# A change to a kernel

A Trainium2 kernel in raw Bass. Each change is traced through the code before it is run; then its result is given, and at the end why.

## The inputs

From the reference program:

~~~python
kernel_name = 'mk_perceiver_d1_seqx_r8_464c55'
~~~

The reference program's inputs, by name, type and shape:

~~~text
x: float32 [2, 32, 512]
ctx_4096: float32 [2, 512, 512]
L0_xattn_W_lin1: float32 [64, 256]
L0_xattn_b_lin1: float32 [64]
L0_xattn_W_lin2: float32 [64, 256]
L0_xattn_b_lin2: float32 [64]
L0_xattn_W_conv1: float32 [32, 64]
L0_xattn_W_conv2: float32 [64, 64]
L0_xattn_W_conv3: float32 [32, 128]
L0_attn_up_w: float32 [128, 512]
L0_attn_gate_w: float32 [128, 512]
L0_attn_local_point: float32 [128]
L0_attn_local_approx_output: float32 [512, 128]
L0_attn_fuse_weight: float32 [512, 128, 6]
L0_attn_discount_factor: float32 [6]
L0_attn_ffn_gate_w: float32 [1248, 512]
L0_attn_ffn_up_w: float32 [1248, 512]
L0_attn_ffn_down_w: float32 [512, 1248]
L0_ffn_weight: float32 [512, 512]
L0_ffn_lora_A: float32 [8, 512, 16]
L0_ffn_lora_B: float32 [8, 16, 512]
L0_ffn_gw1: float32 [32, 512]
L0_ffn_gb1: float32 [32]
L0_ffn_ln_gamma: float32 [32]
L0_ffn_ln_beta: float32 [32]
L0_ffn_gw2: float32 [8, 32]
L0_ffn_gb2: float32 [8]
~~~

## The kernel

This version passes the check below. Parts that the changes do not touch are left out, as marked.

~~~python
import concourse.bass as bass
from concourse import mybir
from contextlib import ExitStack
F32 = mybir.dt.float32
F16 = mybir.dt.float16
BF16 = mybir.dt.bfloat16
I32 = mybir.dt.int32
ALU = mybir.AluOpType
ACT = mybir.ActivationFunctionType
AX = mybir.AxisListType.X
P = 128
B, C, N = 2, 32, 512
K = 10
LEFT = K // 2
M = 4
BITS = 10
NK = N // P
PB = 3
SLOT = 32
BLOCKS = 43
PIECES = 4
PTS = BLOCKS * PB
PTS_LAST = N - (PIECES - 1) * PTS
COLS = BLOCKS * SLOT
NC = BLOCKS * K
STEPS = 2 * B * PIECES
PERMS = ([2, 0, 3, 1], [1, 3, 0, 2])
THIRDS = [(0, 16), (16, 16), (32, 11)]
FSW = LEFT + PIECES * PTS + K
OUT_CH = [C, 2 * C]
QBUF = 5
LINE = list(range(B * PIECES)) + [None] * 2 + list(range(B * PIECES, 2 * B * PIECES))
RANKS_LATER = [[0, 2, 4, 6, 8, 10], [1, 3, 5], [7, 12, 9, 14], [11, 13, 15]]
LATER_ORDER = sum(RANKS_LATER, [])
TAIL_AT = [LINE.index(PIECES * i + PIECES - 1) + 4 for i in range(2 * B)]
HALF_AT = [LINE.index(PIECES * i + 1) + 4 for i in range(B, 2 * B)]
CONV3_AT = LINE.index(2 * B * PIECES - 1) + 1
ROWS_AT = CONV3_AT + 2
FEATURES_AT = [1] + [t + 1 for t in TAIL_AT[:B]]
LAST_STEP = TAIL_AT[-1]
WINDOWS_AT = [[g for g in range(2, STEPS)
               if max(LINE.index(g) - (2 if g % PIECES else 1), 0 if g < PIECES else FEATURES_AT[g // PIECES - 1]) == t]
              for t in range(LAST_STEP + 1)]
def piece_at(t):
    return LINE[t] if 0 <= t < len(LINE) else None
def pieces_up_to(t):
    return sum(g is not None for g in LINE[:max(t + 1, 0)])
def fresh(t):
    ahead = piece_at(t + 1)
    return t in FEATURES_AT and ahead is not None and ahead == PIECES * (1 + FEATURES_AT.index(t))
def value_chunks(g):
    first = B * PIECES
    return 3 * min(g, first) + 6 * max(0, g - first)
F = 1248
FCH = [(i * P, min(P, F - i * P)) for i in range((F + P - 1) // P)]
NF = len(FCH)
FBANKS = [(0, 512, 0), (512, 512, 4), (1024, F - 1024, 8)]
S = 128
G = 6
E = 8
R = 16
T = B * C
CAP = int(3.0 * T / E)
EPS = 1e-5
SCALE = float(1.0 / 32 ** 0.5)
CONST_WIDTHS = [("own", PB), ("i10", K), ("negblk", P), ("posblk", P), ("eps", 1), ("nhalf", 1), ("point", 32),
                ("digit_w", 16), ("rep", P), ("mean0", P), ("mean1", P), ("ones", P), ("off", PB)]
CONST_AT = {name: (sum(w for _, w in CONST_WIDTHS[:i]), w) for i, (name, w) in enumerate(CONST_WIDTHS)}
CONST_W = sum(w for _, w in CONST_WIDTHS)
def gate_up(banks, j):
    n = FBANKS[j][1]
    if j == 2:
        return banks[6][0:T, 0:n], banks[6][0:T, n:2 * n]
    return banks[2 + 2 * j][0:T, 0:n], banks[3 + 2 * j][0:T, 0:n]
def perceiver_layer(nc, x, coords, consts, ident, wlin, wconv, blin, wc3, upgate, local, fuse, gate, up, ffn2a, ffn2b,
                    moe1, moe2, moe3, rowc, gw2, out):
    ctx = ExitStack()
    with ctx:
        def sb(name, shape, dt=F32):
            return ctx.enter_context(nc.sbuf_tensor(name, shape, dt))
        def sem(name):
            return ctx.enter_context(nc.semaphore(name))
        def view(t, p0, np_, off, dims):
            base = t[p0:p0 + np_, :]
            return bass.AP(base.tensor, base.offset + off, [list(base.ap[0])] + [list(d) for d in dims])
        cst = sb("cst", [P, CONST_W])
        def const(name):
            a, w = CONST_AT[name]
            return cst[:, a:a + w]
# ... lines 90 to 176 left out
        s_ps = ctx.enter_context(nc.psum_tensor("s_ps", [P, 3 * 512], F32))
        v_ps = ctx.enter_context(nc.psum_tensor("v_ps", [P, 2 * 512], F32))
        mt_ps = ctx.enter_context(nc.psum_tensor("mt_ps", [P, 512], F32))
        r_ps = ctx.enter_context(nc.psum_tensor("r_ps", [P, 512], F32))
        z_ps = ctx.enter_context(nc.psum_tensor("z_ps", [P, 512], F32))
        banks = [s_ps[:, 0:512], s_ps[:, 512:1024], s_ps[:, 1024:1536], v_ps[:, 0:512], v_ps[:, 512:1024],
                 mt_ps[:, :], r_ps[:, :], z_ps[:, :]]
        def later_bank_at(i):
            n = LATER_ORDER.index(i)
            return (0, 1, 2, 3, 4, 5)[n] if n < 6 else (3, 4, 5)[n % 3]
        def later_bank(i):
            return banks[later_bank_at(i)]
# ... lines 189 to 223 left out
        sorted_ready = sem("sorted_ready")
        fs_ready = sem("fs_ready")
        fold_ready = sem("fold_ready")
        fold_used = sem("fold_used")
# ... lines 228 to 234 left out
        mt_ready = sem("mt_ready")
        sub_ready = sem("sub_ready")
        exp_ready = sem("exp_ready")
        sum_ready = sem("sum_ready")
# ... lines 239 to 244 left out
        h_ready = sem("h_ready")
        hs_ready = sem("hs_ready")
        hs_used = sem("hs_used")
        gc_used = sem("gc_used")
# ... lines 249 to 285 left out
        def wait_features(eng, g):
            eng.wait_ge(fs_ready, 2 * (g // PIECES + 1))
            if g >= QBUF:
                eng.wait_ge(bd_act_ready, 2 * (g - QBUF + 1))
                eng.wait_ge(bd_dve_ready, 2 * (g - QBUF + 1))
                eng.wait_ge(v_ready, value_chunks(g - QBUF + 1))
        def windows_of(eng, g):
            lb, q = divmod(g, PIECES)
            b, first = lb % B, q * PTS
            near = view(fs, 0, P, b * FSW + first, [[PB, BLOCKS], [1, PB], [1, K]])
            mid = view(f4, 0, P, b * PIECES * PTS + first, [[PB, BLOCKS], [1, PB], [0, K]])
            dst = view(qc, 0, P, (g % QBUF) * COLS, [[SLOT, BLOCKS], [K, PB], [1, K]])
            return eng.tensor_tensor(dst, near, mid, ALU.subtract)
        def wait_windows(eng, g):
            lb, q = divmod(g, PIECES)
            if q:
                eng.wait_ge(q_ready, (PIECES - 1) * lb + q)
            else:
                eng.wait_ge(q_first_ready, lb + 1)
# ... lines 305 to 333 left out
        def _(pool):
            step = [0]
            def link(ins):
                step[0] += 1
                ins.then_inc(pool_step, 1)
                pool.wait_ge(pool_step, step[0])
# ... lines 340 to 352 left out
            def rstd(n, col, np_):
                pool.wait_ge(var_ready, n + 1)
                t, w = col
                link(pool.tensor_tensor(t, t, eps_of(np_, w), ALU.add))
                pool.tensor_tensor(t, t, half_of(np_, w), ALU.pow).then_inc(rstd_ready, 1)
            def eps_of(np_, w):
                return view(cst, 0, np_, CONST_AT["eps"][0], [[0, w]])
            def half_of(np_, w):
                return view(cst, 0, np_, CONST_AT["nhalf"][0], [[0, w]])
            def windows(g):
                wait_features(pool, g)
                windows_of(pool, g).then_inc(q_ready, 1)
            def spread_max(g):
                pool.wait_ge(max_ready, g + 1)
                if g >= 1:
                    pool.wait_ge(mt_ready, g)
                pool.tensor_tensor(view(md, 0, P, 0, [[K, BLOCKS], [1, K]]),
                                   view(mx, 0, P, 0, [[1, BLOCKS], [0, K]]),
                                   view(cst, 0, P, CONST_AT["i10"][0], [[0, BLOCKS], [1, K]]),
                                   ALU.mult).then_inc(md_ready, 1)
            rstd(0, (mv[0:C, 1:4:2], 2), C)
            pool.wait_ge(keys_ready, 1)
            for i in range(2 * M):
                at = CONST_AT["digit_w"][0] + (i % 2) * B * M + M + i // 2
                pool.tensor_scalar(lw[1][:, i * N:(i + 1) * N], src2, cst[:, at:at + 1], None, ALU.mult)\
                    .then_inc(late_weights_ready, 1)
            windows(1)
            for t in range(LAST_STEP + 1):
                if piece_at(t - 1) is not None:
                    spread_max(piece_at(t - 1))
                if t == ROWS_AT:
                    for i in range(2):
                        rstd(4 + i, (mv[0:C, 13:14], 1), C)
                if t in TAIL_AT:
                    rstd(6 if t == LAST_STEP else 1 + TAIL_AT.index(t), (mv[:, 3:4], 1), P)
                for g in WINDOWS_AT[t]:
                    if g % PIECES:
                        windows(g)
            for i in range(2):
                rstd(7 + i, (mv[0:C, 15:16], 1), C)
            rstd(9, (rst[:, 1:2], 1), T)
            rstd(10, (rst[:, 3:4], 1), T)
        @block.scalar
        def _(act):
            nc.scalar.preload_act_table_set("natural_log_exp_and_others")
            step = [0]
            def link(ins):
                step[0] += 1
                ins.then_inc(act_step, 1)
                act.wait_ge(act_step, step[0])
            counted = [0]
            def count_smaller(i, bank):
                n = counted[0]
                act.wait_ge(diff_a_ready, n + 1)
                if n >= 2:
                    act.wait_ge(counted_a, n - 1)
                act.activation(junk_sign[n % 2], bank, ACT.Sign, accum_out=sg[:, i:i + 1]).then_inc(counted_a, 1)
                counted[0] += 1
            def repeated_features(lb):
                b = lb % B
                act.wait_ge(rep_ready, lb + 1)
                if lb >= 2:
                    act.wait_ge(q_ready, (PIECES - 1) * (lb - 1))
                    act.wait_ge(q_first_ready, lb - 1)
                    act.wait_ge(centre_ready, lb - 1)
                at = b * PIECES * PTS
                act.activation(f4[:, at:at + N], r_ps[:, :], ACT.Copy).then_inc(rep_used, 1)
                link(act.activation(f16h[:], r_ps[:, :], ACT.Copy))
                act.activation(f16f[:, 0:N], f16h[:], ACT.Copy).then_inc(rep_used, 1)
            def sorted_features(lb):
                b = lb % B
                act.wait_ge(gathered, lb + 1)
                if lb == 0:
                    act.wait_ge(counted_a, 8 + len(RANKS_LATER[0]))
                act.activation(view(gs, 0, P, 0, [[P, NK], [1, M], [M, C]]),
                               view(z_ps, 0, P, 0, [[P, NK], [C, M], [1, C]]), ACT.Copy).then_inc(turned_ready, 1)
                act.wait_ge(sorted_ready, lb + 1)
                at = b * FSW
                act.activation(fs[:, at + LEFT:at + LEFT + N], z_ps[:, :], ACT.Copy).then_inc(fs_ready, 1)
                act.activation(fs[:, at + LEFT + N:at + FSW], view(z_ps, 0, P, N - 1, [[0, FSW - LEFT - N]]),
                               ACT.Copy).then_inc(fs_ready, 1)
            def centre_part(lb):
                b = lb % B
                act.wait_ge(centre_ready, lb + 1)
                if lb >= 2:
                    act.wait_ge(gc_used, lb - 1)
                w = 2 * PTS if lb >= B else PTS
                act.activation(gc[:, b * 2 * PTS:b * 2 * PTS + w], z_ps[:, 0:w], ACT.Copy).then_inc(gc_ready, 1)
            def front(g, h):
                wait_windows(act, g)
                if g >= 2:
                    act.wait_ge(s_ready, g - 1)
                act.activation(view(qbd, 32 * h, 32, (g % 2) * BLOCKS * P + 32 * h, [[P, BLOCKS], [1, SLOT]]),
                               view(qc, 32 * h, 32, (g % QBUF) * COLS, [[SLOT, BLOCKS], [1, SLOT]]),
                               ACT.Copy).then_inc(bd_act_ready, 1)
            def first_of_three(g):
                act.wait_ge(s_ready, g + 1)
                if g >= 2:
                    act.wait_ge(logit_ready, g - 1)
                o = CONST_AT["own"][0]
                act.activation(view(sc, 0, P, (g % 2) * NC, [[K, BLOCKS], [1, K]]),
                               view(s_ps, 0, P, 0, [[SLOT, BLOCKS], [1, K]]), ACT.Copy,
                               scale=cst[:, o:o + 1]).then_inc(part0_ready, 1)
            def exps(g):
                act.wait_ge(sub_ready, g + 1)
                if g >= 1:
                    act.wait_ge(sum_ready, g)
                act.activation(ex[:], sc[:, (g % 2) * NC:(g % 2) * NC + NC], ACT.Exp, scale=SCALE)\
                   .then_inc(exp_ready, 1)
            def logs(g):
                act.wait_ge(sum_ready, g + 1)
                if g >= 1:
                    act.wait_ge(logit_ready, g)
                act.activation(lr[:], r_ps[:, 0:NC], ACT.Ln).then_inc(log_ready, 1)
            def probabilities(g):
# ... lines 468 to 471 left out
                for j in range(PB):
                    act.activation(view(px, 0, P, (g % 2) * COLS + j * K, [[SLOT, BLOCKS], [1, K]]),
                                   view(pn, 0, P, 0, [[K, BLOCKS], [1, K]]), ACT.Exp,
                                   bias=cst[:, o + j:o + j + 1]).then_inc(spread_ready, 1)
            def evacuate(g, j):
                lb, q = divmod(g, PIECES)
                oc = OUT_CH[lb // B]
                side = P // oc
                t0, n = THIRDS[j]
                half = q // side if lb >= B else lb
                if lb >= B and q % side == 0 and j == 0:
                    act.wait_ge(hs_used, 2 * (lb - B) + 1 + half)
                p0 = oc * (q % side)
                act.wait_ge(h_ready, 3 * g + j + 1)
                o = half * PTS * K + t0 * PB * K
                act.activation(hs[p0:p0 + oc, o:o + n * PB * K], z_ps[p0:p0 + oc, 0:n * PB * K], ACT.Copy)\
                   .then_inc(hs_ready, 1)
            def rows_turned(b):
                act.wait_ge(xn_turned, b + 1)
                act.activation(xnT[:, :, b * C:b * C + C], view(banks[2], 0, P, b * C, [[T, NK], [1, C]]), ACT.Copy)\
                   .then_inc(xnT_ready, 1)
            for i in range(8):
                count_smaller(i, banks[2 * i % 8])
            act.wait_ge(pads_set, 11)
            repeated_features(0)
            for i in RANKS_LATER[0]:
                count_smaller(8 + i // 2, later_bank(i))
            sorted_features(0)
            centre_part(0)
            for i in RANKS_LATER[2]:
                if i % 2 == 0:
                    count_smaller(8 + i // 2, later_bank(i))
            for h in range(2):
                front(0, h)
            for t in range(LAST_STEP + 1):
                ahead, last, second, third = (piece_at(t + i) for i in (1, -1, -2, -3))
                feats = 1 + FEATURES_AT.index(t) if t in FEATURES_AT else None
                if feats and second is not None:
                    logs(second)
                if feats:
                    repeated_features(feats)
                if last is not None:
                    first_of_three(last)
                if not feats and second is not None:
                    logs(second)
                if not feats and third is not None:
                    evacuate(third, 0)
                    evacuate(third, 1)
                if second is not None:
                    probabilities(second)
                if ahead is not None and not fresh(t):
                    front(ahead, 0)
                if feats:
                    sorted_features(feats)
                if last is not None:
                    exps(last)
                if third is not None:
                    for j in range(0 if feats else 2, 3):
                        evacuate(third, j)
                if feats:
                    centre_part(feats)
                if ahead is not None and not fresh(t):
                    front(ahead, 1)
                if fresh(t):
                    for h in range(2):
                        front(ahead, h)
                if t == ROWS_AT:
                    rows_turned(0)
            rows_turned(1)
            act.wait_ge(ld_ffn, 80)
            act.activation(edf[:], local_sb[:, 1:1 + G], ACT.Exp, scale=-1.0).then_inc(edf_ready, 1)
            for j, (_, n, _) in enumerate(FBANKS):
                act.wait_ge(gu_ready, j + 1)
                if j >= 1:
                    act.wait_ge(gu_used, j)
                act.activation(sig[:, 0:n], gate_up(banks, j)[0], ACT.Exp, scale=-1.0).then_inc(gu_exp, 1)
            act.wait_ge(top_exp_in, 1)
            act.activation(mo[:, 200:201], mo[:, 199:200], ACT.Exp).then_inc(top_exp, 1)
        @block.vector
        def _(dve):
            step = [0]
            def link(ins):
                step[0] += 1
                ins.then_inc(dve_step, 1)
                dve.wait_ge(dve_step, step[0])
            def mark(ins):
                step[0] += 1
                ins.then_inc(dve_step, 1)
            def settle():
                dve.wait_ge(dve_step, step[0])
            v = dve
            norm = [0]
            def wait_rstd():
                norm[0] += 1
                dve.wait_ge(rstd_ready, norm[0])
# ... lines 567 to 569 left out
            link(v.tensor_reduce(hi, co_sb[:], AX, ALU.max))
            link(v.tensor_tensor(rng, hi, lo, ALU.subtract))
            link(v.tensor_scalar(rng, rng, 1e-6, None, ALU.add))
            link(v.reciprocal(rc, rng))
            link(v.tensor_scalar(sca, rc, float(2 ** BITS - 1), None, ALU.mult))
            v.tensor_scalar(co_sb[:], co_sb[:], lo, sca, ALU.subtract, ALU.mult).then_inc(scaled_co, 1)
            def ln_stats(src):
                for b in range(B):
                    link(v.bn_stats(bst[0:C, 6 * b:6 * b + 6], src[:, b, :]))
                    v.bn_aggr(mv[0:C, 2 * b:2 * b + 2], bst[0:C, 6 * b:6 * b + 6]).then_inc(
                        var_ready if b == B - 1 else dve_step, 1)
                    if b < B - 1:
                        step[0] += 1
                        dve.wait_ge(dve_step, step[0])
# ... lines 584 to 590 left out
            link(v.tensor_tensor(vg, vf, vq, ALU.is_gt))
            link(v.tensor_tensor(vf, vf, vg, ALU.subtract))
            link(v.tensor_scalar(vf, vf, 0.0, float(2 ** BITS - 1), ALU.max, ALU.min))
            def slot(i, n=1):
                return hx[:, 16 * i:16 * (i + n)]
            def slots(first, step_, n):
                return view(hx, 0, P, 16 * first, [[16 * step_, n], [1, 16]])
            def repeated(i, n):
                return view(hx, 0, P, 16 * i, [[0, n], [1, 16]])
# ... lines 600 to 627 left out
            X = [kx[:, 32 * (2 - c) + 16:32 * (2 - c) + 32] for c in range(3)]
# ... lines 629 to 679 left out
            def ln_apply(dst, src):
                wait_rstd()
                for b in range(B):
                    yield v.tensor_scalar(dst[:, b, :], src[:, b, :], mv[0:C, 2 * b:2 * b + 1],
                                          mv[0:C, 2 * b + 1:2 * b + 2], ALU.subtract, ALU.mult)
            for ins in ln_apply(ft[0], x_sb):
                ins.then_inc(ft_ready, 1)
            counted = [0]
            def count_below(i, bank):
                n = counted[0]
                dve.wait_ge(diff_d_ready, n + 1)
                if n >= 2:
                    dve.wait_ge(counted_d, n - 1)
                v.tensor_scalar(junk[n % 2], bank, 0.0, 0.0, ALU.is_lt, ALU.add,
                                accum_out=rk[:, i:i + 1]).then_inc(counted_d, 1)
                counted[0] += 1
# ... lines 696 to 708 left out
            def split(parts, rest, src):
                link(v.tensor_copy(parts[0], src))
                link(v.tensor_tensor(rest[0], src, parts[0], ALU.subtract))
                link(v.tensor_copy(parts[1], rest[0]))
                link(v.tensor_tensor(rest[1], rest[0], parts[1], ALU.subtract))
                return v.tensor_copy(parts[2], rest[1])
            def split_features(lb):
                dve.wait_ge(ft_turned, lb + 1)
                if lb >= 1:
                    dve.wait_ge(gathered, lb)
                split([fpartb[:, i * P:(i + 1) * P] for i in range(3)], [frest[:, i * P:(i + 1) * P] for i in range(2)],
                      z_ps[:, 0:P]).then_inc(parts_ready, 1)
            def split_weights():
                link(split([wparts[:, i * 96:(i + 1) * 96] for i in range(3)],
                           [frest[:, i * P:i * P + 96] for i in range(2)], wnb[:]))
                for half in range(3):
                    for h in range(4):
                        v.tensor_copy(view(wv, 32 * h, 32, half * 3 * P + 32 * h, [[P, 3], [1, 32]]),
                                      view(wparts, 32 * h, 32, 32 * half, [[96, 3], [1, 32]])).then_inc(wv_ready, 1)
            def turn_values(g, third):
                if g >= 2:
                    dve.wait_ge(h_ready, 3 * (g - 1))
                halves = 1 + g // (B * PIECES)
                oc = OUT_CH[g // (B * PIECES)]
                t0, n = THIRDS[third]
                for half in range(halves):
                    c = value_chunks(g) + halves * third + half
                    dve.wait_ge(v_ready, c + 1)
                    at = (g % 2) * 2 * COLS + t0 * oc + half * SLOT
                    v.transpose(view(vt, 0, P, at, [[oc, n], [1, SLOT]]), v_ps[:, (c % 2) * 512:(c % 2) * 512 + n * SLOT])\
                     .then_inc(vt_ready, 1)
            def compact(g):
                dve.wait_ge(part0_ready, g + 1)
                if g >= 1:
                    dve.wait_ge(md_ready, g)
                m0 = CONST_AT["own"][0]
                flat = view(sc, 0, P, (g % 2) * NC, [[K, BLOCKS], [1, K]])
                for j in (1, 2):
                    link(v.scalar_tensor_tensor(flat, view(s_ps, 0, P, j * K, [[SLOT, BLOCKS], [1, K]]),
                                                cst[:, m0 + j:m0 + j + 1], flat, ALU.mult, ALU.add))
                v.tensor_reduce(mx[:], flat, AX, ALU.max).then_inc(max_ready, 1)
            def subtract(g):
                dve.wait_ge(mt_ready, g + 1)
                own = sc[:, (g % 2) * NC:(g % 2) * NC + NC]
                v.tensor_tensor(own, own, mt_ps[:, 0:NC], ALU.add).then_inc(sub_ready, 1)
            def first_windows(g):
                b = g // PIECES % B
                wait_features(dve, g)
                link(windows_of(v, g))
                for i in range(LEFT):
                    w = LEFT - i
                    at = (g % QBUF) * COLS + (i // PB) * SLOT + (i % PB) * K
                    ins = v.tensor_tensor(view(qc, 0, P, at, [[1, w]]),
                                          view(fs, 0, P, b * FSW + LEFT + i + LEFT, [[0, w]]),
                                          view(f4, 0, P, b * PIECES * PTS + i, [[0, w]]), ALU.subtract)
                    if i < LEFT - 1:
                        mark(ins)
                settle()
                ins.then_inc(q_first_ready, 1)
            def front(g, h):
                wait_windows(dve, g)
                if g >= 2:
                    dve.wait_ge(s_ready, g - 1)
                v.tensor_copy(view(qbd, 32 * h, 32, (g % 2) * BLOCKS * P + 32 * h, [[P, BLOCKS], [1, SLOT]]),
                              view(qc, 32 * h, 32, (g % QBUF) * COLS, [[SLOT, BLOCKS], [1, SLOT]]))\
                 .then_inc(bd_dve_ready, 1)
            def logits(g):
                dve.wait_ge(log_ready, g + 1)
                if g >= 1:
                    dve.wait_ge(spread_ready, 3 * g)
                v.scalar_tensor_tensor(pn[:], sc[:, (g % 2) * NC:(g % 2) * NC + NC], SCALE, lr[:], ALU.mult,
                                       ALU.subtract).then_inc(logit_ready, 1)
            def records(layer, half, width, split_, short):
                last = half == layer
                for i in range(split_):
                    a = half * width + i * width // split_
                    z = half * width + (short if last and i == split_ - 1 else (i + 1) * width // split_)
                    yield P, a, z
                if last:
                    yield P - OUT_CH[layer], half * width + short, (half + 1) * width
            def tail_half(lb, half):
                l = lb // B
                if half == 0:
                    dve.wait_ge(ft_ready, 2 + lb)
                dve.wait_ge(hs_ready, 3 * PIECES * (lb + 1) - (6 if half < l else 0))
                at = (half if l else lb) * PTS * K
                pts = slice(half * PTS, half * PTS + PTS)
# ... lines 796 to 804 left out
                dve.wait_ge(hs_used, lb + 1 if l == 0 else 2 * (lb - 1) + half + 1)
            def tail(lb):
                l, b = divmod(lb, B)
                halves = 1 + l
                w = halves * PTS
                dve.wait_ge(gc_ready, lb + 1)
                centre = gc[:, b * 2 * PTS:b * 2 * PTS + w]
                tail_half(lb, l)
                link(v.tensor_scalar(hb[:, 0:w], hb[:, 0:w], 1.0 / K, None, ALU.mult))
                link(v.tensor_tensor(hu[:, 0:w], hb[:, 0:w], centre, ALU.add))
                for j, t in enumerate((hb, hu)):
                    n = 0
                    for half in range(halves):
                        for np_, a, z in records(l, half, PTS, 1, PTS_LAST):
                            mark(v.bn_stats(bsm[0:np_, 18 * j + 6 * n:18 * j + 6 * n + 6], t[0:np_, a:z]))
                            n += 1
                settle()
                mark(v.bn_aggr(mv[:, 10:12], bsm[:, 18:18 + 6 * n]))
                mark(v.bn_aggr(mv[:, 8:10], bsm[:, 0:6 * n]))
                link(v.bn_aggr(mv[:, 0:2], bst[:, 0:6 * (3 * halves + 1)]))
                v.tensor_copy(mv[:, 2:3], mv[:, 10:11]).then_inc(stat_in, 1)
                link(v.tensor_tensor(mv[:, 1:2], mv[:, 1:2], mv[:, 9:10], ALU.subtract))
                mark(v.tensor_tensor(mv[:, 1:2], mv[:, 1:2], mv[:, 11:12], ALU.add))
                link(v.tensor_tensor(hm[:, 0:w], hm[:, 0:w], centre, ALU.add))
                v.tensor_scalar(hm[:, 0:w], hm[:, 0:w], bv_sb[:, l:l + 1], None, ALU.add).then_inc(gc_used, 1)
            def tail_mean(lb):
                dve.wait_ge(stat_mean, 2 * lb + 1)
                link(v.tensor_copy(mv[:, 4:5], mt_ps[:, 440:441]))
                link(v.tensor_tensor(mv[:, 5:6], mv[:, 10:11], mv[:, 4:5], ALU.subtract))
                v.scalar_tensor_tensor(mv[:, 2:3], mv[:, 5:6], mv[:, 5:6], mv[:, 1:2], ALU.mult, ALU.add)\
                 .then_inc(stat_in, 1)
            def tail_variance(lb):
                dve.wait_ge(stat_mean, 2 * lb + 2)
                v.tensor_copy(mv[:, 3:4], mt_ps[:, 440:441]).then_inc(var_ready, 1)
                link(v.tensor_tensor(mv[:, 4:5], mv[:, 4:5], bv_sb[:, lb // B:lb // B + 1], ALU.add))
            def tail_norm(lb):
                l, b = divmod(lb, B)
                w = (1 + l) * PTS
                wait_rstd()
                link(v.tensor_scalar(hn[:, 0:w], hm[:, 0:w], mv[:, 4:5], mv[:, 3:4], ALU.subtract, ALU.mult))
                oc = OUT_CH[l]
                for q in range(PIECES):
                    p0 = 32 * q if l == 0 else 64 * (q % 2)
                    o = 0 if l == 0 else (q // 2) * PTS
                    n = PTS if q < PIECES - 1 else PTS_LAST
                    src = hn[p0:p0 + oc, o:o + n]
                    ins = v.scalar_tensor_tensor(ft[l + 1][:, b, q * PTS:q * PTS + n], src, 0.2, src,
                                                 ALU.mult, ALU.max)
                    if q < PIECES - 1:
                        mark(ins)
                settle()
                ins.then_inc(ft_ready, 1)
            dve.wait_ge(pads_set, 6)
            one_hot(0)
            split_features(0)
            split_weights()
            for i in RANKS_LATER[1]:
# ... lines 862 to 870 left out
            one_hot(1)
            def row_stats(src, at):
                link(v.bn_stats(rst[0:C, 4:10], src))
                v.bn_aggr(mv[0:C, at:at + 2], rst[0:C, 4:10]).then_inc(var_ready, 1)
            def rows(b):
                dve.wait_ge(h3_ready, b + 1)
                h, x_, at = h3[:, b, :], x1[:, b, :], 12 + 2 * b
                mean, root = mv[0:C, at:at + 1], mv[0:C, at + 1:at + 2]
                row_stats(banks[b][0:C, :], at)
                wait_rstd()
                link(v.tensor_scalar(h, banks[b][0:C, :], mean, root, ALU.subtract, ALU.mult))
                link(v.scalar_tensor_tensor(h, h, 0.2, h, ALU.mult, ALU.max))
                link(v.tensor_tensor(x_, x_sb[:, b, :], h, ALU.add))
                row_stats(x_, at)
                mark(v.tensor_copy(xr[C * b:C * b + C, :], x_))
                wait_rstd()
                v.tensor_scalar(h, x_, mean, root, ALU.subtract, ALU.mult).then_inc(xn_ready, 1)
            for t in range(LAST_STEP + 1):
                ahead, last, second = (piece_at(t + i) for i in (1, -1, -2))
                lb = TAIL_AT.index(t) if t in TAIL_AT else None
                if t in FEATURES_AT:
                    split_features(1 + FEATURES_AT.index(t))
                if last is not None:
                    compact(last)
                if second is not None:
                    logits(second)
                for third in range(3):
                    if second is not None:
                        turn_values(second, third)
                    if third != 1:
                        continue
                    if last is not None:
                        subtract(last)
                    if t in HALF_AT:
                        tail_half(B + HALF_AT.index(t), 0)
                    if lb is not None:
                        tail(lb)
                        tail_mean(lb)
                if lb is not None:
                    tail_variance(lb)
                for g in WINDOWS_AT[t]:
                    if g % PIECES == 0:
                        first_windows(g)
                if ahead is not None and not fresh(t):
                    front(ahead, 2)
                    front(ahead, 3)
                if lb is not None:
                    tail_norm(lb)
                if fresh(t):
                    front(ahead, 2)
                    front(ahead, 3)
                if t == ROWS_AT:
                    rows(0)
            rows(1)
            dve.wait_ge(gp_ready, 1)
            dve.wait_ge(edf_ready, 1)
            col = [gp[:, i * T:(i + 1) * T] for i in range(12)]
            up, delta, power, keep, tmp = col[0], col[1], col[2], col[3], col[4:4 + G]
            link(v.tensor_copy(up, banks[0][:, 0:T]))
            link(v.tensor_scalar(delta, banks[1][:, 0:T], local_sb[:, 0:1], None, ALU.subtract))
            link(v.scalar_tensor_tensor(keep, delta, -2.5, up, ALU.is_ge, ALU.mult))
            link(v.scalar_tensor_tensor(keep, delta, 2.5, keep, ALU.is_le, ALU.mult))
            link(v.tensor_copy(power, delta))
            for m in range(G):
                if m:
                    link(v.tensor_tensor(power, power, delta, ALU.mult))
                ins = v.scalar_tensor_tensor(tmp[m], power, edf[:, m:m + 1], up if m < 4 else keep,
# ... lines 938 to 966 left out
            wait_rstd()
            v.tensor_scalar(xn2, x2, rst[:, 0:1], rst[:, 1:2], ALU.subtract, ALU.mult).then_inc(xn2_ready, 1)
            dve.wait_ge(xn2_turned, 1)
            v.tensor_copy(xnT, view(v_ps, 0, P, 0, [[T, NK], [1, T]])).then_inc(xn2T_ready, 1)
# ... lines 971 to 976 left out
            wait_rstd()
            link(v.tensor_scalar(h, h, rst[:, 2:3], rst[:, 3:4], ALU.subtract, ALU.mult))
            link(v.tensor_tensor(h, h, gam, ALU.mult))
            link(v.tensor_tensor(h, h, bet, ALU.add))
# ... lines 981 to 999 left out
            v.tensor_copy(mo[:, 110:126], one).then_inc(picks_ready, 1)
            v.tensor_tensor(mo[:, 199:200], top[:, 1:2], top[:, 0:1], ALU.subtract).then_inc(top_exp_in, 1)
            dve.wait_ge(top_exp, 1)
            link(v.tensor_scalar(mo[:, 201:202], mo[:, 200:201], 1.0, None, ALU.add))
# ... lines 1004 to 1019 left out
        def _(pe):
# ... lines 1021 to 1039 left out
            def differences(b, m, k, bank):
                pe.wait_ge((weights_ready, late_weights_ready)[b], 2 * m + 2)
                for part in range(2):
                    at = (2 * m + part) * N + k * P
                    last = mm(bank, lw[b][:, at:at + P], rhs2[:], start=part == 0, stop=part == 1)
                return last
            for i in range(16):
                if i >= 8:
                    if i % 2 == 0:
                        pe.wait_ge(counted_a, (i - 8) // 2 + 1)
                    else:
                        pe.wait_ge(counted_d, (i - 8) // 2 + 1)
                differences(0, *divmod(i, NK), banks[i % 8]).then_inc(diff_d_ready if i % 2 else diff_a_ready, 1)
            pe.wait_ge(counted_a, 8)
            pe.wait_ge(counted_d, 8)
            def turn_features(lb):
                l, b = divmod(lb, B)
                pe.wait_ge(ft_ready, lb + 1)
                if lb >= 1:
                    pe.wait_ge(gc_ready, lb)
                if lb >= 2:
                    pe.wait_ge(hs_ready, 3 * pieces_up_to(FEATURES_AT[lb - 1] - 4))
                for k in range(NK):
                    last = pe.transpose(z_ps[:, k * C:(k + 1) * C], ft[l][:, b, k * P:(k + 1) * P],
                                        id_sb[0:C, 0:C])
                last.then_inc(ft_turned, 1)
            def repeat_features(lb):
                l, b = divmod(lb, B)
                if lb >= 2:
                    pe.wait_ge(log_ready, pieces_up_to(FEATURES_AT[lb - 1] - 2))
                mm(r_ps[:, :], const("rep")[0:C, :], ft[l][:, b, :], start=True, stop=True).then_inc(rep_ready, 1)
            def gather(lb):
                l, b = divmod(lb, B)
                pe.wait_ge(parts_ready, lb + 1)
                if lb < 2:
                    pe.wait_ge(onehot_ready, 16 * (b + 1))
                for pt in range(NK):
                    for m in range(M):
                        n = 0
                        for k in range(NK):
                            o = ((b * NK + k) * M + PERMS[l][m]) * N + pt * P
                            for part in range(3):
                                last = mm(z_ps[:, pt * P + m * C:pt * P + (m + 1) * C], oh[:, o:o + P],
                                          fpartb[:, part * P + k * C:part * P + (k + 1) * C],
                                          start=n == 0, stop=n == 3 * NK - 1)
                                n += 1
                last.then_inc(gathered, 1)
            def sort_features(lb):
                pe.wait_ge(turned_ready, lb + 1)
                for k in range(NK):
                    last = pe.transpose(z_ps[:, k * P:(k + 1) * P], gs[:, k * P:(k + 1) * P], id_sb[:, :])
                last.then_inc(sorted_ready, 1)
            def centre(lb):
                l = lb // B
                if lb >= 2:
                    pe.wait_ge(hs_ready, 3 * pieces_up_to(FEATURES_AT[lb - 1] - 3))
                pe.wait_ge(rep_used, 2 * (lb + 1))
                pe.wait_ge(fs_ready, 2 * (lb + 1))
                oc = OUT_CH[l]
                side = P // oc
                for q in range(PIECES):
                    p0, o = oc * (q % side), (q // side) * PTS
                    last = mm(z_ps[p0:p0 + oc, o:o + PTS], wn_sb[:, l, 0:oc], f16f[:, q * PTS:(q + 1) * PTS],
                              start=True, stop=True)
                last.then_inc(centre_ready, 1)
            def scores(g):
                pe.wait_ge(bd_act_ready, 2 * (g + 1))
                pe.wait_ge(bd_dve_ready, 2 * (g + 1))
                if g >= 1:
                    pe.wait_ge(max_ready, g)
                d, o = (g % 2) * BLOCKS * P, (g % QBUF) * COLS
                for t in range(BLOCKS):
                    last = mm(s_ps[:, t * SLOT:t * SLOT + PB * K], qbd[:, d + t * P:d + (t + 1) * P],
                              qc[:, o + t * SLOT:o + t * SLOT + PB * K], start=True, stop=True)
                last.then_inc(s_ready, 1)
            def row_max(g):
                pe.wait_ge(md_ready, g + 1)
                if g >= 1:
                    pe.wait_ge(sub_ready, g)
                mm(mt_ps[:, 0:NC], negones, md[:], start=True, stop=True).then_inc(mt_ready, 1)
            def row_sum(g):
                pe.wait_ge(exp_ready, g + 1)
                if g >= 1:
                    pe.wait_ge(log_ready, g)
                at = LINE.index(g) + 1
                if at in FEATURES_AT:
                    pe.wait_ge(rep_used, 2 * (2 + FEATURES_AT.index(at)))
                mm(r_ps[:, 0:NC], posones, ex[:], start=True, stop=True).then_inc(sum_ready, 1)
            def project(g, i):
# ... lines 1129 to 1134 left out
                if c >= 2:
                    pe.wait_ge(vt_ready, c - 1)
                variant = 0 if halves == 1 else 1 + half
                for part in range(3):
                    w = (variant * 3 + part) * P
                    o = (g % QBUF) * COLS + t0 * SLOT
                    last = mm(v_ps[:, (c % 2) * 512:(c % 2) * 512 + n * SLOT], wv[:, w:w + P],
                              qc[:, o:o + n * SLOT], start=part == 0, stop=part == 2)
                last.then_inc(v_ready, 1)
            def attend(g, j):
                lb, q = divmod(g, PIECES)
                l = lb // B
                oc = OUT_CH[l]
                p0 = oc * (q % (P // oc))
                i = 3 * g + j
                at = LINE.index(g) + 3
                if j == 0:
                    pe.wait_ge(spread_ready, 3 * (g + 1))
                    pe.wait_ge(vt_ready, value_chunks(g + 1))
                    pe.wait_ge(gc_ready, 1 + sum(t_ < at for t_ in FEATURES_AT))
                if j == 0 and at in FEATURES_AT:
                    pe.wait_ge(fs_ready, 2 * (2 + FEATURES_AT.index(at)))
                if i >= 1:
                    pe.wait_ge(hs_ready, i)
                t0, n = THIRDS[j]
                for t in range(n):
                    w = vt[:, (g % 2) * 2 * COLS + (t0 + t) * oc:(g % 2) * 2 * COLS + (t0 + t + 1) * oc]
                    a = (g % 2) * COLS + (t0 + t) * SLOT
                    last = mm(z_ps[p0:p0 + oc, t * PB * K:(t + 1) * PB * K], w, px[:, a:a + PB * K],
                              start=True, stop=True)
                last.then_inc(h_ready, 1)
            def conv3(b, parts):
                pe.wait_ge(ft_ready, 5 + (2 in parts and b))
                for j in parts:
                    kk = 64 if j == 2 else 32
                    last = mm(banks[b][0:C, :], wc3_sb[0:kk, j, :], ft[j][0:kk, b, :], start=j == 0, stop=j == 2)
                if 2 in parts:
                    last.then_inc(h3_ready, 1)
            def turn_rows(b):
                pe.wait_ge(xn_ready, b + 1)
                if b:
                    pe.wait_ge(xnT_ready, 1)
                for k in range(NK):
                    last = pe.transpose(banks[2][:, k * T + b * C:k * T + b * C + C], h3[:, b, k * P:(k + 1) * P],
                                        id_sb[0:C, 0:C])
                last.then_inc(xn_turned, 1)
            def average(lb, r):
                pe.wait_ge(stat_in, 2 * lb + r + 1)
                mm(mt_ps[:, 440:441], const(f"mean{lb // B}"), mv[:, 2:3], start=True, stop=True)\
                    .then_inc(stat_mean, 1)
            def later_differences(part):
                for i in RANKS_LATER[part]:
                    n = LATER_ORDER.index(i)
                    before = [j for j in LATER_ORDER[:n] if later_bank_at(j) == later_bank_at(i)]
                    if before:
                        same = [j for j in LATER_ORDER[:LATER_ORDER.index(before[-1]) + 1] if j % 2 == before[-1] % 2]
                        pe.wait_ge(counted_d if before[-1] % 2 else counted_a, 8 + len(same))
                    differences(1, *divmod(i, NK), later_bank(i)).then_inc(diff_d_ready if i % 2 else diff_a_ready, 1)
            turn_features(0)
            repeat_features(0)
            later_differences(0)
            gather(0)
            later_differences(1)
            sort_features(0)
            centre(0)
            later_differences(2)
            pe.wait_ge(wv_ready, 12)
            for t in range(LAST_STEP + 1):
                now, last, second, third = (piece_at(t - i) for i in range(4))
                feats = 1 + FEATURES_AT.index(t) if t in FEATURES_AT else None
                def values(j):
                    if second is not None:
                        halves = 1 + second // (B * PIECES)
                        for i in range(halves * j, halves * j + halves):
                            project(second, i)
                def outputs(j):
                    if third is not None:
                        attend(third, j)
                if feats:
                    turn_features(feats)
                    repeat_features(feats)
                    values(0)
                    values(1)
                    gather(feats)
                    if last is not None:
                        row_max(last)
                    sort_features(feats)
                    outputs(0)
                    values(2)
                    outputs(1)
                    outputs(2)
                else:
                    outputs(0)
                    values(0)
                    outputs(1)
                    values(1)
                    if last is not None:
                        row_max(last)
                    outputs(2)
                    values(2)
                if t in TAIL_AT:
                    if last is not None:
                        pe.wait_ge(sub_ready, last + 1)
                    average(TAIL_AT.index(t), 0)
                if last is not None:
                    row_sum(last)
                if t in TAIL_AT:
                    average(TAIL_AT.index(t), 1)
                if now == 0:
                    pe.wait_ge(counted_a, 16)
                if now is not None:
                    scores(now)
                if now == 0:
                    later_differences(3)
                    pe.wait_ge(counted_d, 16)
                if feats:
                    centre(feats)
                if t == CONV3_AT:
                    pe.wait_ge(max_ready, STEPS)
                if t == CONV3_AT + 1:
                    conv3(0, [0, 1, 2])
                if t == ROWS_AT:
                    conv3(1, [0, 1])
                    turn_rows(0)
            conv3(1, [2])
            turn_rows(1)
            pe.wait_ge(xnT_ready, 2)
            pe.wait_ge(ld_ffn, 80)
# ... lines 1263 to 1267 left out
            def hidden(j):
                f0, n, _ = FBANKS[j]
                for which, bank in enumerate(gate_up(banks, j)):
                    for k in range(NK):
                        w = up_sb[:, k * F + f0:k * F + f0 + n] if which else gate_sb[:, k, f0:f0 + n]
                        last = mm(bank, xnT[:, k, :], w, start=k == 0, stop=k == NK - 1)
                last.then_inc(gu_ready, 1)
# ... lines 1275 to 1317 left out
            def main_product(k):
                mm(z_ps[0:T, :], xnT[:, k, :], moe2_sb[:, k * N:(k + 1) * N], start=k == 0, stop=False)
# ... lines 1320 to 1370 left out
def kernel(**inputs):
# ... lines 1372 to 1375 left out
    def chunks(w):
        return w.reshape(-1, P, w.shape[1]).transpose(1, 0, 2).reshape(P, -1)
    def rows(v):
        return np.broadcast_to(v, (T, v.shape[0]))
# ... lines 1380 to 1386 left out
    laid = {
# ... lines 1388 to 1392 left out
        "wconv": np.stack([np.tile(a["L0_xattn_W_conv1"].T, (1, 4)), np.tile(a["L0_xattn_W_conv2"].T, (1, 2))], axis=1),
# ... lines 1394 to 1412 left out
    for name, value in laid.items():
        value = np.ascontiguousarray(value)
        arrays[f"in_{name}"] = value
        args[name] = nc.dram_tensor(f"in_{name}", value.shape, mybir.dt.from_np(value.dtype), kind="ExternalInput").ap()
    out = nc.dram_tensor("out_x", (T, N), F32, kind="ExternalOutput").ap()
# ... lines 1418 to 1421 left out
~~~

## The check

Each version is built for the chip and then run in the instruction-level simulator with its race detector on. The run must end, and the outputs must be finite and agree with the reference within bounds. A version can fail by a data race, a semaphore race, a deadlock, NaN or inf, wrong values, a read of memory that it has not written, or a refusal by the build. The simulator fills memory that was never written with NaN and refuses most reads of bytes that still belong to an earlier tile.

## Change 1, to the kernel above

~~~diff
--- before.py
+++ after.py
@@ -29,14 +29,14 @@
 FSW = LEFT + PIECES * PTS + K
 OUT_CH = [C, 2 * C]
 QBUF = 5
-LINE = list(range(B * PIECES)) + [None] * 2 + list(range(B * PIECES, 2 * B * PIECES))
+LINE = list(range(2 * B * PIECES))
 RANKS_LATER = [[0, 2, 4, 6, 8, 10], [1, 3, 5], [7, 12, 9, 14], [11, 13, 15]]
 LATER_ORDER = sum(RANKS_LATER, [])
 TAIL_AT = [LINE.index(PIECES * i + PIECES - 1) + 4 for i in range(2 * B)]
 HALF_AT = [LINE.index(PIECES * i + 1) + 4 for i in range(B, 2 * B)]
 CONV3_AT = LINE.index(2 * B * PIECES - 1) + 1
 ROWS_AT = CONV3_AT + 2
-FEATURES_AT = [1] + [t + 1 for t in TAIL_AT[:B]]
+FEATURES_AT = [1] + TAIL_AT[:B]
 LAST_STEP = TAIL_AT[-1]
 WINDOWS_AT = [[g for g in range(2, STEPS)
                if max(LINE.index(g) - (2 if g % PIECES else 1), 0 if g < PIECES else FEATURES_AT[g // PIECES - 1]) == t]
@@ -378,13 +378,15 @@
                     .then_inc(late_weights_ready, 1)
             windows(1)
             for t in range(LAST_STEP + 1):
-                if piece_at(t - 1) is not None:
+                if piece_at(t - 1) is not None and t not in TAIL_AT[:B]:
                     spread_max(piece_at(t - 1))
                 if t == ROWS_AT:
                     for i in range(2):
                         rstd(4 + i, (mv[0:C, 13:14], 1), C)
                 if t in TAIL_AT:
                     rstd(6 if t == LAST_STEP else 1 + TAIL_AT.index(t), (mv[:, 3:4], 1), P)
+                if t in TAIL_AT[:B]:
+                    spread_max(piece_at(t - 1))
                 for g in WINDOWS_AT[t]:
                     if g % PIECES:
                         windows(g)
@@ -506,15 +508,11 @@
             for t in range(LAST_STEP + 1):
                 ahead, last, second, third = (piece_at(t + i) for i in (1, -1, -2, -3))
                 feats = 1 + FEATURES_AT.index(t) if t in FEATURES_AT else None
-                if feats and second is not None:
-                    logs(second)
-                if feats:
-                    repeated_features(feats)
                 if last is not None:
                     first_of_three(last)
-                if not feats and second is not None:
+                if second is not None:
                     logs(second)
-                if not feats and third is not None:
+                if third is not None:
                     evacuate(third, 0)
                     evacuate(third, 1)
                 if second is not None:
@@ -522,14 +520,16 @@
                 if ahead is not None and not fresh(t):
                     front(ahead, 0)
                 if feats:
+                    if third is not None:
+                        evacuate(third, 2)
+                    repeated_features(feats)
                     sorted_features(feats)
                 if last is not None:
                     exps(last)
-                if third is not None:
-                    for j in range(0 if feats else 2, 3):
-                        evacuate(third, j)
                 if feats:
                     centre_part(feats)
+                elif third is not None:
+                    evacuate(third, 2)
                 if ahead is not None and not fresh(t):
                     front(ahead, 1)
                 if fresh(t):
@@ -888,17 +888,27 @@
             for t in range(LAST_STEP + 1):
                 ahead, last, second = (piece_at(t + i) for i in (1, -1, -2))
                 lb = TAIL_AT.index(t) if t in TAIL_AT else None
-                if t in FEATURES_AT:
+                if t in TAIL_AT[:B]:
+                    tail(lb)
+                    logits(second)
+                    tail_mean(lb)
+                    turn_values(second, 0)
+                    tail_variance(lb)
+                    turn_values(second, 1)
+                    tail_norm(lb)
                     split_features(1 + FEATURES_AT.index(t))
-                if last is not None:
                     compact(last)
-                if second is not None:
-                    logits(second)
-                for third in range(3):
+                    turn_values(second, 2)
+                    subtract(last)
+                else:
+                    if t in FEATURES_AT:
+                        split_features(1 + FEATURES_AT.index(t))
+                    if last is not None:
+                        compact(last)
                     if second is not None:
-                        turn_values(second, third)
-                    if third != 1:
-                        continue
+                        logits(second)
+                        turn_values(second, 0)
+                        turn_values(second, 1)
                     if last is not None:
                         subtract(last)
                     if t in HALF_AT:
@@ -906,15 +916,17 @@
                     if lb is not None:
                         tail(lb)
                         tail_mean(lb)
-                if lb is not None:
-                    tail_variance(lb)
+                    if second is not None:
+                        turn_values(second, 2)
+                    if lb is not None:
+                        tail_variance(lb)
                 for g in WINDOWS_AT[t]:
                     if g % PIECES == 0:
                         first_windows(g)
                 if ahead is not None and not fresh(t):
                     front(ahead, 2)
                     front(ahead, 3)
-                if lb is not None:
+                if lb is not None and t not in TAIL_AT[:B]:
                     tail_norm(lb)
                 if fresh(t):
                     front(ahead, 2)
@@ -1058,7 +1070,7 @@
                 if lb >= 1:
                     pe.wait_ge(gc_ready, lb)
                 if lb >= 2:
-                    pe.wait_ge(hs_ready, 3 * pieces_up_to(FEATURES_AT[lb - 1] - 4))
+                    pe.wait_ge(hs_ready, 3 * pieces_up_to(FEATURES_AT[lb - 1] - 3))
                 for k in range(NK):
                     last = pe.transpose(z_ps[:, k * C:(k + 1) * C], ft[l][:, b, k * P:(k + 1) * P],
                                         id_sb[0:C, 0:C])
@@ -1091,8 +1103,6 @@
                 last.then_inc(sorted_ready, 1)
             def centre(lb):
                 l = lb // B
-                if lb >= 2:
-                    pe.wait_ge(hs_ready, 3 * pieces_up_to(FEATURES_AT[lb - 1] - 3))
                 pe.wait_ge(rep_used, 2 * (lb + 1))
                 pe.wait_ge(fs_ready, 2 * (lb + 1))
                 oc = OUT_CH[l]
@@ -1152,8 +1162,6 @@
                     pe.wait_ge(spread_ready, 3 * (g + 1))
                     pe.wait_ge(vt_ready, value_chunks(g + 1))
                     pe.wait_ge(gc_ready, 1 + sum(t_ < at for t_ in FEATURES_AT))
-                if j == 0 and at in FEATURES_AT:
-                    pe.wait_ge(fs_ready, 2 * (2 + FEATURES_AT.index(at)))
                 if i >= 1:
                     pe.wait_ge(hs_ready, i)
                 t0, n = THIRDS[j]
@@ -1210,36 +1218,37 @@
                 def outputs(j):
                     if third is not None:
                         attend(third, j)
+                tail = TAIL_AT.index(t) if t in TAIL_AT else None
+                outputs(0)
+                values(0)
+                outputs(1)
+                if feats and tail is not None:
+                    average(tail, 0)
+                values(1)
                 if feats:
+                    if tail is not None:
+                        average(tail, 1)
+                    outputs(2)
+                    values(2)
                     turn_features(feats)
                     repeat_features(feats)
-                    values(0)
-                    values(1)
                     gather(feats)
                     if last is not None:
                         row_max(last)
                     sort_features(feats)
-                    outputs(0)
-                    values(2)
-                    outputs(1)
-                    outputs(2)
                 else:
-                    outputs(0)
-                    values(0)
-                    outputs(1)
-                    values(1)
                     if last is not None:
                         row_max(last)
                     outputs(2)
                     values(2)
-                if t in TAIL_AT:
-                    if last is not None:
-                        pe.wait_ge(sub_ready, last + 1)
-                    average(TAIL_AT.index(t), 0)
+                    if tail is not None:
+                        if last is not None:
+                            pe.wait_ge(sub_ready, last + 1)
+                        average(tail, 0)
                 if last is not None:
                     row_sum(last)
-                if t in TAIL_AT:
-                    average(TAIL_AT.index(t), 1)
+                if tail is not None and not feats:
+                    average(tail, 1)
                 if now == 0:
                     pe.wait_ge(counted_a, 16)
                 if now is not None:
~~~

### Trace

1. The diff, hunk by hunk.
- `LINE` loses its two empty steps and `FEATURES_AT` becomes `[1] + TAIL_AT[:B]`. This shifts the feature steps after the first and the layer-1 steps.
- Pool: at `TAIL_AT[:B]`, `spread_max` moves behind `rstd` (md, mx, mv).
- ACT: `repeated_features` now follows `logs`, the evacuations and `probabilities`; `evacuate(third, 2)` precedes it (r_ps, z_ps, f4, f16f, hs).
- DVE: a special order for steps in `TAIL_AT[:B]`; `tail_norm` is skipped later in those steps.
- PE `turn_features`: hs_ready bound goes from -4 to -3. `centre` loses an hs_ready wait and `attend` loses an fs_ready wait.
- PE loop: in a features step, attends and projections come before the features; averages move forward without the `sub_ready` wait (mt_ps).

2. Step numbers. `LINE` is 0..15, `TAIL_AT` = [7, 11, 15, 19], `FEATURES_AT` = [1, 7, 11], `HALF_AT` = [13, 17], CONV3_AT 16, ROWS_AT 18, LAST_STEP 19. `fresh(7)` has ahead 8 = 4*2 and `fresh(11)` has ahead 12 = 4*3, both true; `fresh(1)` is false. Windows: step 7 makes 8 and 9, step 8 makes 10, step 9 makes 11, step 11 makes 12 and 13, step 12 makes 14, step 13 makes 15. Every piece from 2 to 15 appears once.

3. First changed trip, t=1, with last=0 and no second or third. ACT: first_of_three(0), front(2,0), repeated(1), sorted(1), exps(0), centre_part(1), front(2,1). front(2,0) needs q_ready 2 (Pool windows(2) at t=0) and s_ready 1 (scores(0) at t=0). PE: turn(1), repeat(1), gather(1), row_max(0), sort(1), row_sum(0), as before. No engine waits on a later item here.

4. Does t=7 deadlock? PE runs attend(4,0), project(5,0), attend(4,1), average(0,0), project(5,1), average(0,1), attend(4,2), project(5,2), turn(2), repeat(2), gather(2), row_max(6), sort(2), row_sum(6), scores(7), centre(2).
- DVE `tail(0)` needs hs_ready 12 (piece 3 evacuated at t=6) and gc_ready 1; it gives stat_in 1.
- logits(5) needs log_ready 6; ACT logs(5) needs sum_ready 6, from row_sum(5) at t=6.
- tail_mean needs stat_mean 1. average(0,0) sits behind attend(4,1), which needs hs_ready 13 from evacuate(4,0); on ACT that precedes `probabilities(5)`.
- turn_values(5,0) needs v_ready 16. tail_variance needs stat_mean 2; average(0,1) is behind chunk 16, needing vt_ready 15, already met.
- project(5,2), chunk 17, needs vt_ready 16, given by turn_values(5,0).
- tail_norm needs rstd_ready 2. Pool now does `rstd(1)` before `spread_max(6)`, matching DVE, where compact(6) comes afterwards.
- turn(2) needs ft_ready 3, gc_ready 2 and hs_ready 3*pieces_up_to(4) = 15, from evacuate(4,2). That call follows probabilities(5), which needs logit_ready 6, given before tail_mean.
- row_max(6) needs md_ready 7, from compact(6) then Pool; subtract(6) then frees exps(6).
- centre(2) needs fs_ready 6 and rep_used 6; centre_part(2) needs gc_used 1 from tail(0). front(8) needs q_first_ready 3 from first_windows(8), which needs fs_ready 6.

The chain has no cycle.

5. t=11 doubles the chunks: `value_chunks(9)` = 30. project chunks 30, 31 need vt_ready 29, 30. Chunks 32 and 33 need 31 and 32, and they stand before average(1,1). Is that a cycle with tail_variance(1)? turn_values(9,0) gives 31 and 32 before tail_variance and after tail_mean, which needs only average(1,0). Chunks 34 and 35 need 33 and 34, from turn_values(9,1), before tail_norm(1). No cycle there either.

6. mt_ps without `pe.wait_ge(sub_ready, last + 1)`: can average(0,0) write while DVE reads for subtract(5)? At t=6 PE ran row_sum(5), which waits exp_ready 6; exps(5) waits sub_ready 6. So that read is finished. subtract(6) is now after the averages, and row_max(6) waits md_ready 7, downstream of compact(6), itself after tail_norm and hence after the var_ready read. average(0,1) waits stat_in 2, after the linked copy of column 440. `start=True` clears bits in the bank, as the Trainium skill's PSUM page states, but no accumulation is open there.

7. z_ps, where waits were removed. turn(2) follows hs_ready 15, which covers every evacuation of piece 4. split reads, then `parts_ready`, then gather; `gathered`, ACT copy, `turned_ready`, sort, ACT copy, `fs_ready`, centre. Thus centre needs no hs_ready wait. The next attend is (5,0) at t=8: at=8 gives gc_ready 1+2 = 3, centre_part(2)'s value. attend(4,0) has at=7 and gc_ready 2; it now runs before the features, so its removed fs_ready wait of 6 had to go. At t=11, hs_ready is 27, pieces 0..8.

8. r_ps: repeat(2) waits log_ready pieces_up_to(5) = 6, so logs(5) has read. row_sum(6) waits rep_used 2*3 = 6. For t=11 the values are 10 and 8. Both match the ACT order logs, then repeated.

9. Is f4, fs or qc overwritten early? repeated(2) waits q_ready 3 and q_first_ready 1, all layer-0 b=0 windows; f16f was read by centre(1), whose centre_ready 2 ACT saw in centre_part(1). windows(9) uses slot 4, waiting bd counts 10 and v_ready 15. windows(13) waits 18 and 30. Pool does spread_max before windows, so exps are not blocked.

10. hs regions: evacuate(8,0) at t=11 needs hs_used 1 (tail 0, t=7). evacuate(10,0) at t=13 needs 2 (tail 1, t=11). evacuate(12,0) at t=15 needs 3 (half at t=13). evacuate(14,0) at t=17 needs 4 (t=15). tail_half(2,0) at t=13 needs hs_ready 30, piece 9 evacuated at t=12, and ft_ready 4.

11. Counts and the last trips. DVE norm order is 0, tails at 7, 11, 15, rows(0) twice at 18, tail at 19; Pool gives rstd 1, 2, 3, 4, 5, 6 at the same places. At t=15 and 19 `feats` is None; at t=15 PE keeps the sub_ready wait and DVE keeps turn 0, 1, subtract, tail, turn 2. conv3(0) at 17 needs ft_ready 5, from tail_norm(2) at 15. The spacing of 15, 16, 17, 18, 19 equals the former 17 to 21.

12. Each piece is still compacted, subtracted, turned and evacuated in three thirds: the `elif third` branch and the `feats` branch exclude each other. PE's local `tail` is in another function than DVE's `tail()`. No new operand form appears.

13. Lines left out: the waits at the heads of `probabilities` and `project` and part of `tail_half` are not visible. The natural px reuse wait of h_ready 12 for piece 5 is met at t=6, but this cannot be confirmed.

14. Weighing. No fault was found. The riskiest new access is the early average into mt_ps without the direct sub_ready wait; exps's `act.wait_ge(sub_ready, g + 1)` followed by row_sum's `pe.wait_ge(exp_ready, g + 1)` closes it. The next risk is a deadlock at t=11, closed by turn_values(9,0) standing before tail_variance(1). The forecast is a pass.

Verdict before the run: it passes the check (chance of passing: 88 in 100).

### Result

The version passed the check.

## Why change 1 passed

A near version deadlocked:

~~~text
DeadlockException: Deadlock detected!
simulate(): machine quiescent with 46 timeline(s) still parked — deadlock:
  core 0 I-1570: parked on SemWait { wait: SyncWait { sync_type: semaphore, id: 163, ant_name: Some("stat_mean"), wait_mode: sem_ge_imm, wait_value: Some(3), wait_reg: None }, receive_overhead_ns: 7 }
  core 0 I-175: parked on SemWait { wait: SyncWait { sync_type: semaphore, id: 125, ant_name: Some("var_ready"), wait_mode: sem_ge_imm, wait_value: Some(3), wait_reg: None }, receive_overhead_ns: 35 }
[cut]
~~~

From that version to this one:

~~~diff
--- before.py
+++ after.py
@@ -1223,12 +1223,12 @@
                 values(0)
                 outputs(1)
+                if feats and tail is not None:
+                    average(tail, 0)
                 values(1)
                 if feats:
                     if tail is not None:
-                        average(tail, 0)
+                        average(tail, 1)
                     outputs(2)
                     values(2)
-                    if tail is not None:
-                        average(tail, 1)
                     turn_features(feats)
                     repeat_features(feats)
~~~

The tightest place is t = 11, the first tail step whose `second` is a layer-1 piece, 9. There `values(1)` projects chunks 32 and 33, and `pe.wait_ge(vt_ready, c - 1)` asks for 31 and 32. `value_chunks(9)` is 30, so both counts come from `turn_values(second, 0)`. The vector queue issues that only after `tail_mean(lb)`, which waits for `stat_mean` 3. `average(tail, 0)`, placed before `values(1)`, supplies the 3.

The near version had `values(1)` first. PE then needs `vt_ready` 31, while the vector engine needs the average queued behind it. The message fits: `stat_mean` value 3 is `2 * lb + 1` for lb = 1, and `var_ready` value 3 is Pool's `rstd(2)`, waiting for `tail_variance(1)`. PE's park is likely in the cut part.

At t = 7 one chunk per third leaves `values(1)` needing only `vt_ready` 15, already reached, so that step got through.

The second average had the same fault. Behind `values(2)`, whose chunks 34 and 35 need 33 and 34 from `turn_values(second, 1)`, it would block `tail_variance`; that half alone was not run. The rule is in the code: each queue is in order, so a producer must not stand behind a wait that depends on its consumer.

On a chip. No chip run of this version is shown, and a pass in the simulator leaves that open.

The trace in hindsight. The forecast was right. Step 5 decided it: chunks 32 and 33 need 31 and 32, given after `tail_mean`, "which needs only average(1,0)"; step 4's PE order has that average ahead of the chunk. Step 14 ranks the `mt_ps` access first, although the near version broke at the order of step 5; for that order it names only `turn_values` before `tail_variance`, and the place of `average(tail, 0)` before `values(1)` matters equally. Step 13 rests on left-out lines of `probabilities`, `project` and `tail_half`; the pass settles those doubts for the simulator only.

To carry over. When reductions are moved between double-buffered projections on one queue, recount the buffer-reuse waits for the trip with the most chunks, and check that each reduction precedes any wait its own consumer's queue must satisfy later.
